# A change to a kernel

A Trainium2 kernel in raw Bass. Each change is traced through the code before it is run; then its result is given, and at the end why.

## The inputs

The reference program's inputs, by name, type and shape:

~~~text
L0_attn_x: float32 [8, 1024, 256]
L0_attn_Wq: float32 [16, 256, 16]
L0_attn_Wk: float32 [16, 256, 16]
L0_attn_Wv: float32 [16, 256, 16]
L0_ffn_Wg: float32 [256, 1024]
L0_ffn_bg: float32 [1024]
L0_ffn_Wu: float32 [256, 1024]
L0_ffn_bu: float32 [1024]
L0_ffn_Wd: float32 [1024, 256]
L0_ffn_bd: float32 [256]
L0_ffn_Wq: float32 [256, 512]
L0_ffn_keys: float32 [4, 64, 2, 64]
L0_ffn_down_embed: float32 [1024, 256]
L0_ffn_up_embed: float32 [1024, 256]
L1_attn_wq: float32 [128, 256]
L1_attn_wk: float32 [128, 256]
L1_attn_wv: float32 [128, 256]
L1_attn_wo: float32 [256, 128]
L1_ffn_Wm: float32 [256, 256]
L1_ffn_bm: float32 [256]
L1_ffn_expert_emb: float32 [32, 16]
L1_ffn_W1: float32 [16, 32, 128]
L1_ffn_b1: float32 [16, 128]
L1_ffn_W2: float32 [16, 128, 32]
L1_ffn_b2: float32 [16, 32]
L1_ffn_Wo: float32 [256, 256]
L1_ffn_bo: float32 [256]
~~~

## The kernel

This version passes the check below. Parts that the changes do not touch are left out, as marked.

~~~python
from contextlib import ExitStack
import numpy as np
import concourse.bass as bass
from concourse import mybir
F32 = mybir.dt.float32
BF16 = mybir.dt.bfloat16
F32R = mybir.dt.float32r
ALU = mybir.AluOpType
ACT = mybir.ActivationFunctionType
AX = mybir.AxisListType
P = 128
D = 256
DC = D // P
T = 1024
KT = T // P
BANK = 512
EPS = 1e-5
FAR = -1e30
def wait(engine, sem, value):
    if not isinstance(value, int) or value > 0:
        engine.wait_ge(sem, value)
# ... lines 22 to 26 left out
            def _(sp):
                for b in range(B):
                    sp.dma_start(X[:, KT * b:KT * (b + 1), :],
                                 x[b].rearrange("(t p) d -> p t d", p=P)).then_inc(loaded[b], 16)
                loads(sp)
            @block.gpsimd
            def _(pool):
                consts(pool)
            @block.vector
            def _(dve):
                for b in range(B):
                    dve.wait_ge(loaded[b], 16)
                    for t in range(KT):
                        tile_stats(nc, X, STATS, KT * b + t)
def tile_stats(nc, X, STATS, t):
    nc.vector.bn_stats(STATS[:, t, :], X[:, t, :])
def ln_scales(nc, STATS, MEAN, RS, tag, loads=None, consts=None):
# ... lines 44 to 50 left out
                def _(sp):
                    loads(sp)
            if consts is not None:
                @block.gpsimd
                def _(pool):
                    consts(pool)
# ... lines 57 to 80 left out
            def _(act):
                act.wait_ge(var_ready, 1)
                nc.scalar.activation(SD, VE, ACT.Sqrt).then_inc(sd_ready, 1)
def causal_attention(nc, x, X, STATS, MEAN, RS, B, Wq, Wk, Wv, ident, identb):
# ... lines 85 to 91 left out
    KR = len(PARTS_Q) * HS
    KW = 62
    KM = KW + 2
    SCALE = 1.0 / float(np.sqrt(D))
# ... lines 96 to 98 left out
    GROUPS = [(g, c, kt) for g in range(2) for c in range(2) for kt in range(4 * (c + 1))]
# ... lines 100 to 118 left out
        at = 6
# ... lines 120 to 141 left out
        total, spent, at, done = sum(w for _, w in pieces), 0.0, 0, 0.0
# ... lines 143 to 155 left out
        n, (g, c, _) = i // NG, GROUPS[i % NG]
# ... lines 157 to 168 left out
    with ExitStack() as ctx:
        def sb(name, shape, dt=F32):
            return ctx.enter_context(nc.sbuf_tensor(name, shape, dt))
        def sem(name):
            return ctx.enter_context(nc.semaphore(name))
# ... lines 174 to 178 left out
        XT = sb("xnT", [P, DC, T])
        V = sb("values", [P, 2, KT, HH * HV + 32 - HV])
        QS = sb("q_stack", [P, 2, NPAIR, T], F32R)
        KS = sb("k_stack", [P, 2, NPAIR, T], F32R)
        PT = sb("probsT", [P, NPT, G, BANK])
        PC = sb("split_parts", [P, 3, 2, BANK], F32R)
        XN = sb("xn", [P, 2, D])
        M2 = sb("maxima", [P, HH, 2 * KT])
        NM = sb("row_max", [P, 2, G * KT])
        MP = sb("max_parts", [G * KT, 2, P], F32R)
        OS = sb("outT", [P, 2, BANK])
        RZ = sb("recip_sum", [P, 4, G])
        WS = [PT[:, 0, i, :].rearrange("p (c f h d) -> p c f d h", c=DC, f=2, h=HH) for i in range(2)]
        ON = OS[:, :, 0:4 * G * HS].rearrange("p a (t j d) -> p a t j d", t=4, j=G)
        F = [ctx.enter_context(nc.psum_tensor(f"front{i}", [P, BANK], F32)) for i in range(3)]
        ST = [ctx.enter_context(nc.psum_tensor(f"scoresT{i}", [P, 2, BANK], F32)) for i in range(2)]
# ... lines 195 to 197 left out
        weights_in = sem("weights_in")
# ... lines 199 to 203 left out
        xn_ready = sem("xn_ready")
        front_done = sem("front_done")
        freed = {False: sem("front_free"), True: sem("front_free_act")}
# ... lines 207 to 216 left out
        pv_done = sem("pv_done")
# ... lines 218 to 247 left out
        block = ctx.enter_context(nc.Block())
# ... lines 249 to 296 left out
        def _(pool):
            for i in MASKED:
                pool.wait_ge(probs_ready, 2 * i + 2)
                at = first_query(*GROUPS[i % NG][1:])
                tile = PT[:, i % NPT, :, at:at + P]
                nc.gpsimd.affine_select(out=tile, in_=tile, compare_op=ALU.is_ge, fill=0.0, base=0,
                                        pattern=[[0, G], [1, P]], channel_multiplier=-1).then_inc(masked, 1)
# ... lines 304 to 312 left out
            def turn_x(k, n, t):
                pe.wait_ge(xn_ready, KT * (n // 2) + t + 1)
                bank_free(k)
                for c in range(DC):
                    mm = nc.tensor.transpose(F[k % 3][:, c * P:(c + 1) * P], XN[:, t % 2, c * P:(c + 1) * P], ident[:, :])
                mm.then_inc(front_done, 1)
# ... lines 319 to 409 left out
            def turn_x(k, n, t):
                act.wait_ge(front_done, k + 1)
                nc.scalar.activation(XT[:, :, t * P:(t + 1) * P], F[k % 3][:, 0:D].rearrange("p (c t) -> p c t", c=DC),
                                     ACT.Copy).then_inc(freed[True], 1)
            def values(k, n, q):
                if q == 0 and n >= 2:
                    act.wait_ge(pv_done, NG * (n - 1))
                act.wait_ge(front_done, k + 1)
                nc.scalar.activation(V[:, n % 2, 4 * q:4 * q + 4, 0:HH * HV].rearrange("p t (h d) -> p t h d", h=HH)[:, :, :, 0:HS],
                                     F[k % 3][:, :].rearrange("p (t h d) -> p t h d", t=4, h=HH), ACT.Copy)\
                  .then_inc(freed[True], 1)
            def project(k, n, u):
                at, uses = (4 * n + u) % 3, (4 * n + u) // 3
                wait(act, parts_stored[at], 16 * 3 * uses)
                act.wait_ge(front_done, k + 1)
                nc.scalar.activation(PC[:, at, 0, :], F[k % 3][:, :], ACT.Copy).then_inc(rounded, 1)
# ... lines 426 to 450 left out
            def norm(b, t):
                at = KT * b + t
                nc.vector.tensor_scalar(XN[:, t % 2, :], X[:, at, :], MEAN[:, at:at + 1], RS[:, at:at + 1],
                                        ALU.subtract, ALU.mult).then_inc(xn_ready, 1)
            def turn_x(k, n, t):
                if t == 0:
                    norm(n // 2, 0)
                    norm(n // 2, 1)
                if t + 2 < KT:
                    dve.wait_ge(front_done, k + 1)
                    norm(n // 2, t + 2)
            def project(k, n, u):
                dve.wait_ge(rounded, SPLITS.index(("p", n, u)) + 1)
                at = (4 * n + u) % 3
                nc.vector.tensor_tensor(PC[:, at, 1, :], F[k % 3][:, :], PC[:, at, 0, :].bitcast(F32), ALU.subtract)\
                  .then_inc(freed[False], 1)
# ... lines 467 to 511 left out
def expert_weights(nc, WQ, KY, DN, loaded, MT, DT, WQT, KB, ident):
    NK, _, H, KD = KY.shape
    NB = DN.shape[1]
# ... lines 515 to 575 left out
def expert_ffn(nc, X, STATS, MEAN, RS, B, Wg, bg, Wu, bu, Wd, bd, Wq, keys, down, up, ident):
    H, NK, _, KD = keys.shape
    NE = down.shape[0]
    NB = NE // P
# ... lines 580 to 583 left out
    TM = TT * P
# ... lines 585 to 587 left out
    with ExitStack() as ctx:
        def sb(name, shape, dt=F32):
            return ctx.enter_context(nc.sbuf_tensor(name, shape, dt))
        def sem(name):
            return ctx.enter_context(nc.semaphore(name))
# ... lines 593 to 601 left out
        XN = sb("xn0", [P, 2, D])
        XT = sb("xnT0", [P, 2, DC, TM])
        SM = sb("sims", [P, 2, TT, 2, H, NK])
        A = sb("pair_sums", [P, H, NE])
        S = sb("expert_weight", [P, TT, NE])
# ... lines 607 to 612 left out
        NMX = sb("neg_max", [P, TT * H])
        RZ = sb("recip_z", [P, TT * H])
        SUM = sb("weight_sum", [P, TT])
# ... lines 616 to 621 left out
        DN = early[:, sizes[2]:sizes[3]].rearrange("p (b d) -> p b d", b=NB)
# ... lines 623 to 643 left out
        weights_in = sem("weights0_in")
        ln_scales(nc, STATS, MEAN, RS, "f0", loads)
        expert_weights(nc, WQ, KY, DN, prep_in, MT, DT, WQT, KB, ident)
        R = [ctx.enter_context(nc.psum_tensor(f"dense{i}", [P, BANK], F32)) for i in range(4)]
        E = [ctx.enter_context(nc.psum_tensor(f"pair_exp{i}", [P, NE], F32)) for i in range(2)]
        biased = sem("biased")
        xn_ready = sem("xn0_ready")
        front_done = sem("front0_done")
        front_free = sem("front0_free")
# ... lines 653 to 666 left out
        w_ready = sem("w_ready")
        out_done = sem("out_done")
        out_free = sem("out_free")
        block = ctx.enter_context(nc.Block())
        def front_at(m, kind, t):
            return 2 * TT * m + TT * kind + t + 1
        def ring(m):
            units = []
# ... lines 675 to 680 left out
        def _(pe):
# ... lines 682 to 693 left out
            def turn_weights(bank, m, t, a):
                pe.wait_ge(s_ready, m + 1)
                for e in range(4):
                    mm = nc.tensor.transpose(bank[:, e * P:(e + 1) * P],
                                             S[:, t, (4 * a + e) * P:(4 * a + e + 1) * P], ident[:, :])
                mm.then_inc(st_done, 1)
            def consumed(unit):
                kind, m, t, a = unit
# ... lines 702 to 705 left out
            def ring_unit(m, j):
                units = ring(m)
# ... lines 708 to 711 left out
                kind, n, t, a = units[j]
# ... lines 713 to 770 left out
            for k in range(4 * TT):
                m, kind, t = k // (2 * TT), k // TT % 2, k % TT
# ... lines 773 to 803 left out
        def _(act):
# ... lines 805 to 826 left out
            def exps(m, t):
# ... lines 828 to 830 left out
                T = TT * m + t
# ... lines 832 to 852 left out
            for m in range(NM):
                units = ring(m)
# ... lines 855 to 863 left out
        def _(dve):
            dve.wait_ge(weights_in, ALL_IN)
            def norm(m, t):
# ... lines 867 to 870 left out
                at = TT * m + t
                nc.vector.tensor_scalar(XN[:, t % 2, :], X[:, at, :], MEAN[:, at:at + 1], RS[:, at:at + 1],
                                        ALU.subtract, ALU.mult).then_inc(xn_ready, 1)
            def top_sims(m, t):
                wait(dve, masked, H * TT * m)
                dve.wait_ge(front_free, front_at(m, 1, t))
# ... lines 877 to 879 left out
            def candidates(m):
                dve.drain()
# ... lines 882 to 884 left out
                dve.drain()
# ... lines 886 to 888 left out
            def less_max(m):
                dve.drain()
                nc.vector.tensor_scalar(NMX[:, :], T8[:, :, 0], -1.0, None, ALU.mult)
                nc.vector.tensor_tensor(TD[:, :, :], T8[:, :, :], T8[:, :, 0:1].to_broadcast([P, TT * H, TOPK]), ALU.subtract)
                dve.drain()
                dve.sem_inc(td_ready, 1)
            def hidden(m, f):
                dve.wait_ge(u_done, FB * m + f + 1)
                dve.wait_ge(dg_free, ND * m + NB + f + 1)
                nc.vector.scalar_tensor_tensor(out=HT[:, f, :], in0=R[2 + f % 2][:, :], scalar=buc[:, f:f + 1],
                                               in1=GS[:, f % 2, :], op0=ALU.add, op1=ALU.mult).then_inc(h_done, 1)
            def top_sum(m):
                dve.wait_ge(e8_ready, m + 1)
                nc.vector.tensor_reduce(RZ[:, :], E8[:, :, :], AX.X, ALU.add)
                dve.drain()
                nc.vector.reciprocal(RZ[:, :], RZ[:, :]).then_inc(rz_ready, 1)
                dve.wait_ge(rz_ready, m + 1)
            def mask(m, t, h):
                T = TT * m + t
                dve.wait_ge(e_ready, H * T + h + 1)
                nc.vector.scalar_tensor_tensor(out=E[h % 2][:, :], in0=A[:, h, :],
                                               scalar=T8[:, H * t + h, TOPK - 1:TOPK], in1=E[h % 2][:, :],
                                               op0=ALU.is_ge, op1=ALU.mult).then_inc(masked, 1)
            def sum_up(m, t, h):
                T = TT * m + t
                dve.wait_ge(masked, H * T + h + 1)
                if h == 1:
                    dve.wait_ge(s_begun, T + 1)
                else:
                    dve.wait_ge(summed, 3 * T + h - 1)
                nc.vector.scalar_tensor_tensor(out=S[:, t, :], in0=E[h % 2][:, :], scalar=RZ[:, H * t + h:H * t + h + 1],
                                               in1=S[:, t, :], op0=ALU.mult, op1=ALU.add,
                                               accum_out=SUM[:, t:t + 1] if h == H - 1 else None).then_inc(summed, 1)
# ... lines 922 to 926 left out
            def rest_to_last(m):
                dve.drain()
                nc.vector.tensor_scalar(SUM[:, :], SUM[:, :], -1.0, float(H), ALU.mult, ALU.add)
                dve.drain()
                nc.vector.tensor_tensor(S[:, :, NE - 1], S[:, :, NE - 1], SUM[:, :], ALU.add).then_inc(s_ready, 1)
            def weigh(m, t, a):
                dve.wait_ge(st_done, 2 * (TT * m + t) + a + 1)
                dve.wait_ge(dg_free, ND * m + NB)
                part = SD[:, 4 * a:4 * a + 4, t * P:(t + 1) * P]
                j = [u[1:] for u in ring(m)].index((m, t, a))
                nc.vector.tensor_tensor(part, R[j % 2][:, :].rearrange("p (e t) -> p e t", e=4), part, ALU.mult)\
                  .then_inc(w_ready, 1)
            def add(m, t):
                if t == 0:
                    dve.wait_ge(biased, m + 1)
                dve.wait_ge(out_done, TT * m + t + 1)
                nc.vector.tensor_tensor(X[:, TT * m + t, :], X[:, TT * m + t, :], R[2 + t % 2][:, 0:D], ALU.add)\
                  .then_inc(out_free, 1)
            def first_half(m):
# ... lines 946 to 948 left out
                for f in range(FB):
# ... lines 950 to 956 left out
                    if m + 2 < NM and f >= FB - 2:
                        norm(m + 2, f - (FB - 2))
            def second_half(m):
# ... lines 960 to 962 left out
                for t in range(TT):
                    weigh(m, t, 0)
                    weigh(m, t, 1)
                    if t:
                        add(m, t - 1)
                    if t == 1 and m + 2 < NM:
                        norm(m + 2, 2)
                        norm(m + 2, 3)
# ... lines 971 to 974 left out
                add(m, TT - 1)
                dve.drain()
                for t in range(TT):
                    tile_stats(nc, X, STATS, TT * m + t)
            for m in range(2):
                for t in range(TT):
                    norm(m, t)
            for t in range(TT):
                top_sims(0, t)
            candidates(0)
            for t in range(TT):
                top_pairs(0, t)
            less_max(0)
            for f in range(FB):
                hidden(0, f)
            top_sum(0)
            for t in range(TT):
                choose(0, t)
            rest_to_last(0)
            for t in range(TT):
                top_sims(1, t)
            candidates(1)
            for t in range(TT):
                top_pairs(1, t)
            less_max(1)
            norm(2, 0)
            norm(2, 1)
            second_half(0)
            for m in range(1, NM):
                first_half(m)
                second_half(m)
def rotation_tables(T, hd):
# ... lines 1007 to 1261 stand in the diff
    G = P // HD
    HC = D // P
    H = G * HC
    TT = 4
    TM = TT * P
    NM = B * KT // TT
    NU = HC * E
    NP = 2 * NU
    HPB = 3
    GE, GGROUPS = 4, 4
    NG = NU // GE
    with ExitStack() as ctx:
        def sb(name, shape, dt=F32):
            return ctx.enter_context(nc.sbuf_tensor(name, shape, dt))
        def sem(name):
            return ctx.enter_context(nc.semaphore(name))
        wm = sb("wm_sb", [P, DC, D])
        wo = sb("wo_sb", [P, HC, D])
        w1s = sb("w1_stack", [P, E, I], F32R)
        w2 = sb("w2_sb", [I, E, HD])
        embd = sb("emb_diag", [P, G, E])
        bmc = sb("bm_col", [P, HC])
        b1c = sb("b1_col", [I, E])
        b2c = sb("b2_col", [P, E])
        bor = sb("bo_rows", [P, D])
        XN = sb("xn2", [P, TT, D])
        XT = sb("xnT2", [P, DC, TM])
        HX = sb("slices", [P, HC, TM])
        PCH = sb("slice_parts", [P, HC, 2, TM], F32R)
        HS = sb("slice_stack", [P, 2, H, TM], F32R)
# ... lines 1292 to 1298 left out
        RZ = sb("gate_recip", [P, TT, H])
# ... lines 1300 to 1304 left out
        HP = [ctx.enter_context(nc.psum_tensor(f"hidden{i}", [P, 2, TM], F32)) for i in range(HPB)]
        OP = ctx.enter_context(nc.psum_tensor("expert_out", [P, TM], F32))
        MB = ctx.enter_context(nc.psum_tensor("misc_bank", [P, TM], F32))
# ... lines 1308 to 1315 left out
        w1_ready = sem("w1_ready")
        weights_in = sem("weights2_in")
        zeroed = sem("zeroed2")
        xn_ready = sem("xn2_ready")
# ... lines 1320 to 1336 left out
        for j in range(G):
            row = slice(HD * j, HD * (j + 1))
# ... lines 1339 to 1341 left out
        def loads(sp):
            sp.wait_ge(zeroed, 1)
            for dst, src in moves:
                sp.dma_start(dst, src, allow_slow_non_contiguous=True).then_inc(weights_in, 16)
        def consts(pool):
            nc.gpsimd.memset(embd[:, :, :], 0.0).then_inc(zeroed, 1)
        ln_scales(nc, STATS, MEAN, RS, "f1", loads, consts)
        block = ctx.enter_context(nc.Block())
        FRONT = [("n", 0), ("n", 1), ("x", 0), ("x", 1), ("x", 2), ("x", 3), ("h", 0), ("s", 0), ("h", 1), ("s", 1),
                 ("l", 0), ("m", 0), ("m", 1), ("d", 0), ("r", 0), ("k", 0), ("w", 0), ("g", 0)]
        ON_PE = "xhlg"
        FRONT_AT = dict(zip((0, 1, 2, 3, 4, 5, 6, 7, 8, 9, 10, 11, 12, 13, 18, 19, 20, 22), FRONT))
# ... lines 1354 to 1362 left out
        @block.sync
        def _(sp):
            def store_slices(m, par, c):
                sp.wait_ge(slices_ready, HC * m + c + 1)
                sp.dma_start(slice_d[par, :, c * P:(c + 1) * P, :].rearrange("s r t -> r s t"),
                             PCH[:, c, :, :].bitcast(F32)).then_inc(slices_stored[c], 16)
            def load_slices(m, par, c, s):
# ... lines 1370 to 1373 left out
            def store_gates(m, par):
                sp.wait_ge(misc_free, before(m) + 1)
                sp.dma_start(gate_d[par], GTS[:, :]).then_inc(gates_stored, 16)
# ... lines 1377 to 1410 left out
        def _(pe):
            pe.sem_inc(o_done, 2)
            pe.wait_ge(weights_in, ALL_IN)
            def turn_x(m, t, k):
                pe.wait_ge(xn_ready, TT * m + t + 1)
                pe.wait_ge(misc_free, k + 1)
                for c in range(DC):
                    mm = nc.tensor.transpose(MB[:, c * P:(c + 1) * P], XN[:, t, c * P:(c + 1) * P], ident[:, :])
                mm.then_inc(misc_done, 1)
            def project(m, h, k):
                pe.wait_ge(misc_free, k + 1)
                for c in range(DC):
                    mm = nc.tensor.matmul(MB[:, :], wm[:, c, h * P:(h + 1) * P], XT[:, c, :],
                                          start=(c == 0), stop=(c == DC - 1))
                mm.then_inc(misc_done, 1)
# ... lines 1426 to 1469 left out
            front = {"x": turn_x, "h": project, "l": logits, "g": turn_gates}
# ... lines 1471 to 1544 left out
        def _(dve):
# ... lines 1546 to 1548 left out
            def norm(m, half, _):
                for t in range(2 * half, 2 * half + 2):
                    nc.vector.tensor_scalar(XN[:, t, :], X[:, TT * m + t, :], MEAN[:, TT * m + t:TT * m + t + 1],
                                            RS[:, TT * m + t:TT * m + t + 1], ALU.subtract, ALU.mult).then_inc(xn_ready, 1)
            def turn_x(m, t, k):
                dve.wait_ge(misc_done, k + 1)
                nc.vector.tensor_copy(XT[:, :, t * P:(t + 1) * P], MB[:, 0:D].rearrange("p (c t) -> p c t", c=DC))\
                  .then_inc(misc_free, 1)
            def project(m, h, k):
                dve.wait_ge(misc_done, k + 1)
                wait(dve, slices_stored[h], 16 * m)
                nc.vector.tensor_scalar(HX[:, h, :], MB[:, :], bmc[:, h:h + 1], None, ALU.add)
                nc.vector.tensor_scalar(PCH[:, h, 0, :], MB[:, :], bmc[:, h:h + 1], None, ALU.add)\
                  .then_inc(misc_free, 1)
# ... lines 1563 to 1617 left out
            front = {"n": norm, "x": turn_x, "h": project, "s": split, "l": logits, "m": maxima, "d": less_max,
# ... lines 1619 to 1665 left out
def program(nc, a, out):
    B = a["L0_attn_x"].shape[0]
    NT = B * KT
    with ExitStack() as ctx:
        X = ctx.enter_context(nc.sbuf_tensor("x_tiles", [P, NT, D], F32))
        MEAN = ctx.enter_context(nc.sbuf_tensor("ln_mean", [P, NT], F32))
        RS = ctx.enter_context(nc.sbuf_tensor("ln_rstd", [P, NT], F32))
        STATS = ctx.enter_context(nc.sbuf_tensor("ln_stats", [P, NT, 6], F32))
        ident = ctx.enter_context(nc.sbuf_tensor("ident", [P, P], F32))
# ... lines 1675 to 1710 left out
~~~

## The check

Each version is built for the chip and then run in the instruction-level simulator with its race detector on. The run must end, and the outputs must be finite and agree with the reference within bounds. A version can fail by a data race, a semaphore race, a deadlock, NaN or inf, wrong values, a read of memory that it has not written, or a refusal by the build. The simulator fills memory that was never written with NaN and refuses most reads of bytes that still belong to an earlier tile.

## Change 1, to the kernel above

~~~diff
--- before.py
+++ after.py
@@ -1007,255 +1007,357 @@
     inv_freq = (1.0 / np.float32(10000.0) ** (np.arange(0, hd, 2, dtype=np.float32) / np.float32(hd))).astype(np.float32)
     ang = np.maximum(np.arange(T, dtype=np.float32) - 1, 0)[None, :] * inv_freq[:, None]
     cos, sin = np.cos(ang), np.sin(ang)
-    return (np.concatenate([cos, cos]).astype(np.float32), np.concatenate([-sin, sin]).astype(np.float32))
+    root = float(hd) ** -0.25
+    return ((root * np.concatenate([cos, cos])).astype(np.float32), (root * np.concatenate([-sin, sin])).astype(np.float32))
 def rotary_attention(nc, X, STATS, MEAN, RS, B, Wq, Wk, Wv, Wo, cos_d, sin_d, ident):
     HD = Wq.shape[0]
-    SCALE = 1.0 / float(np.sqrt(HD))
-    UNITS = [("x", t) for t in range(KT)] + [("v", 0), ("r", 0, 0, 0), ("v", 1)] + \
-            [("r", side, q, swapped) for side in range(2) for q in range(2) for swapped in range(2)][1:]
-    UPB = len(UNITS)
-    UNITS_AT = [range(0, 4), range(4, 8), range(8, 9), range(9, 11), range(11, 13), range(13, 14),
-                range(14, 16), range(16, 17), range(17, 18), range(0), range(0)]
+    half = HD // 2
+    NT = B * KT
+    GROUPS = [(4 * g, 4) for g in range(NT // 4 - 1)] + [(NT - 4, 2), (NT - 2, 1), (NT - 1, 1)]
+    GROUP_OF = [g for g, (_, size) in enumerate(GROUPS) for _ in range(size)]
+    PV_AT = {start + size + 1: g for g, (start, size) in enumerate(GROUPS)}
+    FRONT_FIRST = [("x", 0), ("x", 1), ("k", 0), ("q", 0), ("x", 2), ("x", 3), ("k", 1), ("q", 1)]
+    FRONT_AT = {0: [("x", 0), ("x", 1)], 2: [("k", 0), ("q", 0)], 3: [("v", 0)],
+                4: [("x", 2), ("x", 3)], 6: [("k", 1), ("q", 1)], 7: [("v", 1)]}
+    SIDES = "qk"
+    R_ORDER = [("k", 0), ("q", 0), ("k", 1), ("q", 1)]
+    def front_units(n):
+        b, t = divmod(n, KT)
+        units = [("v", 0, t)] if n < 2 else []
+        if b + 1 < B:
+            units = units + [(kind, b + 1, i) for kind, i in FRONT_AT.get(t, [])]
+        return units
+    def y_units(n):
+        if n - 1 not in PV_AT:
+            return []
+        start, size = GROUPS[PV_AT[n - 1]]
+        return [("y", start + i, min(2, size - i)) for i in range(0, size, 2)]
+    def turn_units(n):
+        return [("t", n - 1, i) for i in range(2)] if 1 <= n <= NT else []
+    STEPS = NT + 3
+    RING = [(kind, 0, i) for kind, i in FRONT_FIRST]
+    for n in range(STEPS):
+        RING = RING + y_units(n) + front_units(n) + turn_units(n)
+    PLACE = {unit: j for j, unit in enumerate(RING)}
     with ExitStack() as ctx:
         def sb(name, shape, dt=F32):
             return ctx.enter_context(nc.sbuf_tensor(name, shape, dt))
         def sem(name):
             return ctx.enter_context(nc.semaphore(name))
         RAW = sb("w_raw", [P, 4, D])
-        WT = sb("w_turned", [P, 5, DC, HD])
+        WT = sb("w_turned", [P, 3, DC, HD])
         WOT = sb("woT", [HD, D])
         COS = sb("cos_sb", [HD, T])
         SIN = sb("sin_sb", [HD, T])
-        XN = sb("xn1", [P, KT, D])
+        XN = sb("xn1", [P, 2, 2, D])
         XT = sb("xnT1", [P, DC, T])
-        QR = sb("q_turned", [HD, 2, T])
-        KR = sb("k_turned", [HD, 2, T])
-        RC = sb("rot_cos_part", [HD, BANK])
-        RSN = sb("rot_sin_part", [HD, BANK])
+        QK = sb("turned_qk", [HD, 2, 2, T])
+        RC = sb("rot_cos_part", [HD, 2, BANK])
+        SW = sb("swapped_part", [HD, 2, BANK])
         V = sb("values1", [P, 2, KT, HD])
         PQ = sb("probs", [P, 2, T])
-        PT = sb("probsT1", [P, 2, KT, P])
-        OT = sb("outT1", [HD, 2, P])
-        MX = sb("row_max1", [P, 2, 2])
-        NB = sb("neg_max1", [P, 2])
-        ZS = sb("row_sum", [P, 4])
-        RZ = sb("recip_sum1", [P, 4])
-        F = [ctx.enter_context(nc.psum_tensor(f"front1_{i}", [P, BANK], F32)) for i in range(2)]
-        SC = ctx.enter_context(nc.psum_tensor("scores1", [P, T], F32))
-        TP = ctx.enter_context(nc.psum_tensor("turned1", [P, KT, P], F32))
+        PT = sb("probsT1", [P, 2, KT, 4 * P])
+        OT = sb("outT1", [HD, 2, 4 * P])
+        NMX = sb("neg_max1", [P, 2])
+        ZS = sb("row_sum", [P, KT])
+        RZ = sb("recip_sum1", [P, KT])
+        R = [ctx.enter_context(nc.psum_tensor(f"ring1_{i}", [P, BANK], F32)) for i in range(3)]
+        SC = [ctx.enter_context(nc.psum_tensor(f"scores1_{i}", [P, T], F32)) for i in range(2)]
         OP = ctx.enter_context(nc.psum_tensor("pv1", [P, BANK], F32))
-        YP = ctx.enter_context(nc.psum_tensor("proj1", [P, BANK], F32))
-        weights_in = sem("weights1_in")
-        front_done = sem("front1_done")
-        front_free = sem("front1_free")
+        w_in = [sem(f"weight1_{n}_in") for n in "qkvo"]
+        rot_in = sem("rotation_in")
+        w_done = sem("w1_done")
+        w_ready = sem("w1_ready")
         xn_ready = sem("xn1_ready")
+        x_done = sem("x1_done")
+        xt_ready = sem("xt1_ready")
+        r_done = sem("r1_done")
+        rc_ready = sem("rc1_ready")
+        sw_ready = sem("sw1_ready")
+        sin_ready = sem("sin1_ready")
+        rope_ready = sem("rope1_ready")
+        v_done = sem("v1_done")
+        v_ready = sem("v1_ready")
         scores_done = sem("scores1_done")
         max_ready = sem("max1_ready")
         exp_done = sem("exp1_done")
-        turned_done = sem("turned1_done")
-        turned_act = sem("turned1_act")
-        turned_dve = sem("turned1_dve")
+        t_done = sem("t1_done")
+        pt_ready = sem("pt1_ready")
         pv_done = sem("pv1_done")
         ot_ready = sem("ot1_ready")
-        out_done = sem("out1_done")
+        y_done = sem("y1_done")
+        recip_ready = sem("recip1_ready")
         x_added = sem("x1_added")
         def loads(sp):
             for i, w in enumerate((Wq, Wk, Wv)):
-                sp.dma_start(RAW[0:HD, i, :], w).then_inc(weights_in, 16)
+                sp.dma_start(RAW[0:HD, i, :], w).then_inc(w_in[i], 16)
             sp.dma_start(RAW[:, 3, :].rearrange("p (a h) -> p a h", a=2), Wo.rearrange("(a p) h -> p a h", p=P))\
-              .then_inc(weights_in, 16)
-            sp.dma_start(COS[:, :], cos_d).then_inc(weights_in, 16)
-            sp.dma_start(SIN[:, :], sin_d).then_inc(weights_in, 16)
+              .then_inc(w_in[3], 16)
+            sp.dma_start(COS[:, :], cos_d).then_inc(rot_in, 16)
+            sp.dma_start(SIN[:, :], sin_d).then_inc(rot_in, 16)
         ln_scales(nc, STATS, MEAN, RS, "a1", loads)
         block = ctx.enter_context(nc.Block())
+        def bank_of(unit):
+            return R[PLACE[unit] % 3]
+        def x_count(b, i):
+            return 4 * b + i + 1
+        def r_count(kind, b, i):
+            return 4 * b + R_ORDER.index((kind, i)) + 1
+        def v_count(b, i):
+            return 2 * b + i + 1
+        def y_count(start):
+            return sum((size + 1) // 2 for s, size in GROUPS if s + size <= start) + \
+                (start - GROUPS[GROUP_OF[start]][0]) // 2 + 1
         @block.tensor
         def _(pe):
-            pe.sem_inc(turned_done, 2)
-            pe.sem_inc(pv_done, 2)
-            pe.sem_inc(out_done, 2)
-            pe.wait_ge(weights_in, 16 * 6)
+            def freed(unit):
+                if PLACE[unit] < 3:
+                    pe.wait_ge(w_ready, 4)
+                    return
+                kind, b, i = RING[PLACE[unit] - 3]
+                if kind == "x":
+                    pe.wait_ge(xt_ready, x_count(b, i))
+                elif kind in SIDES:
+                    pe.wait_ge(rc_ready, r_count(kind, b, i))
+                    pe.wait_ge(sw_ready, 2 * r_count(kind, b, i))
+                elif kind == "v":
+                    pe.wait_ge(v_ready, v_count(b, i))
+                elif kind == "t":
+                    pe.wait_ge(pt_ready, 2 * b + i + 1)
+                else:
+                    pe.wait_ge(x_added, b + i)
+            def turn_x(unit):
+                _, b, i = unit
+                freed(unit)
+                pe.wait_ge(xn_ready, x_count(b, i))
+                for k in range(2):
+                    for c in range(DC):
+                        mm = nc.tensor.transpose(bank_of(unit)[:, (DC * k + c) * P:(DC * k + c + 1) * P],
+                                                 XN[:, i % 2, k, c * P:(c + 1) * P], ident[:, :])
+                mm.then_inc(x_done, 1)
+            def project(unit):
+                kind, b, i = unit
+                freed(unit)
+                pe.wait_ge(xt_ready, x_count(b, 2 * i + 1))
+                for c in range(DC):
+                    mm = nc.tensor.matmul(bank_of(unit)[:, :], WT[:, SIDES.index(kind), c, :],
+                                          XT[:, c, i * BANK:(i + 1) * BANK], start=(c == 0), stop=(c == DC - 1))
+                mm.then_inc(r_done, 1)
+            def values(unit):
+                _, b, i = unit
+                freed(unit)
+                pe.wait_ge(xt_ready, x_count(b, 2 * i + 1))
+                for t in range(4):
+                    for c in range(DC):
+                        mm = nc.tensor.matmul(bank_of(unit)[:, t * P:(t + 1) * P],
+                                              XT[:, c, (4 * i + t) * P:(4 * i + t + 1) * P], WT[:, 2, c, :],
+                                              start=(c == 0), stop=(c == DC - 1))
+                mm.then_inc(v_done, 1)
+            def front(unit):
+                if unit[0] == "x":
+                    turn_x(unit)
+                elif unit[0] == "v":
+                    values(unit)
+                else:
+                    project(unit)
+            def scores(n):
+                b, t = divmod(n, KT)
+                pe.wait_ge(rope_ready, r_count("q", b, t // 4))
+                wait(pe, exp_done, n - 1)
+                for q in range(2):
+                    pe.wait_ge(rope_ready, r_count("k", b, q))
+                    mm = nc.tensor.matmul(SC[n % 2][:, q * BANK:(q + 1) * BANK], QK[:, 0, b % 2, t * P:(t + 1) * P],
+                                          QK[:, 1, b % 2, q * BANK:(q + 1) * BANK], start=True, stop=True)
+                mm.then_inc(scores_done, 1)
+            def turn_probs(unit):
+                _, n, i = unit
+                freed(unit)
+                pe.wait_ge(exp_done, n + 1)
+                for k in range(4):
+                    mm = nc.tensor.transpose(bank_of(unit)[:, k * P:(k + 1) * P],
+                                             PQ[:, n % 2, (4 * i + k) * P:(4 * i + k + 1) * P], ident[:, :])
+                mm.then_inc(t_done, 1)
+            def weighted_values(g):
+                start, size = GROUPS[g]
+                b = start // KT
+                pe.wait_ge(pt_ready, 2 * (start + size))
+                pe.wait_ge(v_ready, v_count(b, 1))
+                wait(pe, ot_ready, g)
+                for k in range(KT):
+                    mm = nc.tensor.matmul(OP[:, 0:size * P], V[:, b % 2, k, :], PT[:, g % 2, k, 0:size * P],
+                                          start=(k == 0), stop=(k == KT - 1))
+                mm.then_inc(pv_done, 1)
+            def out_projection(unit):
+                _, start, size = unit
+                g = GROUP_OF[start]
+                freed(unit)
+                pe.wait_ge(ot_ready, g + 1)
+                for i in range(size):
+                    at = start + i - GROUPS[g][0]
+                    mm = nc.tensor.matmul(bank_of(unit)[:, i * D:(i + 1) * D], OT[:, g % 2, at * P:(at + 1) * P],
+                                          WOT[:, :], start=True, stop=True)
+                mm.then_inc(y_done, 1)
             for i in range(4):
-                pe.wait_ge(front_free, i + 1)
+                pe.wait_ge(w_in[i], 16)
+                wait(pe, w_ready, i - 1)
                 for c in range(DC):
-                    mm = nc.tensor.transpose(F[i % 2][:, c * P:(c + 1) * P], RAW[:, i, c * P:(c + 1) * P], ident[:, :])
-                mm.then_inc(front_done, 1)
-            pe.wait_ge(front_free, 4 + 2)
-            def fill(b, u):
-                k = 4 + UPB * b + u
-                kind = UNITS[u][0]
-                bank = F[u % 2]
+                    mm = nc.tensor.transpose(R[i % 2][:, c * P:(c + 1) * P], RAW[:, i, c * P:(c + 1) * P], ident[:, :])
+                mm.then_inc(w_done, 1)
+            for kind, i in FRONT_FIRST:
+                front((kind, 0, i))
+            for n in range(STEPS):
+                if n < NT:
+                    scores(n)
+                for unit in y_units(n):
+                    out_projection(unit)
+                for unit in front_units(n):
+                    front(unit)
+                if n in PV_AT:
+                    weighted_values(PV_AT[n])
+                for unit in turn_units(n):
+                    turn_probs(unit)
+        @block.gpsimd
+        def _(pool):
+            def norm(b, i):
+                wait(pool, x_done, x_count(b, i) - 2)
+                for k in range(2):
+                    at = KT * b + 2 * i + k
+                    op = nc.gpsimd.tensor_scalar(XN[:, i % 2, k, :], X[:, at, :], MEAN[:, at:at + 1], RS[:, at:at + 1],
+                                                 ALU.subtract, ALU.mult)
+                op.then_inc(xn_ready, 1)
+            def rotate(kind, b, i):
+                n = r_count(kind, b, i)
+                tok = slice(i * BANK, (i + 1) * BANK)
+                pool.wait_ge(sw_ready, 2 * n)
+                nc.gpsimd.tensor_tensor(SW[:, n % 2, :], SW[:, n % 2, :], SIN[:, tok], ALU.mult).then_inc(sin_ready, 1)
+                pool.wait_ge(sin_ready, n)
+                pool.wait_ge(rc_ready, n)
+                nc.gpsimd.tensor_tensor(QK[:, SIDES.index(kind), b % 2, tok], RC[:, n % 2, :], SW[:, n % 2, :], ALU.add)\
+                  .then_inc(rope_ready, 1)
+            pool.wait_ge(rot_in, 32)
+            for i in range(2):
+                norm(0, i)
+            for kind, i in FRONT_FIRST[2:]:
                 if kind == "x":
-                    pe.wait_ge(xn_ready, KT * b + UNITS[u][1] + 1)
-                if u == KT:
-                    pe.wait_ge(front_free, k + 2)
-                pe.wait_ge(front_free, k + 1)
-                if kind == "x":
-                    t = UNITS[u][1]
-                    for c in range(DC):
-                        mm = nc.tensor.transpose(bank[:, c * P:(c + 1) * P], XN[:, t, c * P:(c + 1) * P], ident[:, :])
-                elif kind == "v":
-                    i = UNITS[u][1]
-                    for t in range(4):
-                        for c in range(DC):
-                            mm = nc.tensor.matmul(bank[:, t * P:(t + 1) * P],
-                                                  XT[:, c, (4 * i + t) * P:(4 * i + t + 1) * P], WT[:, 4, c, :],
-                                                  start=(c == 0), stop=(c == DC - 1))
+                    norm(0, i)
                 else:
-                    _, side, q, swapped = UNITS[u]
-                    for c in range(DC):
-                        mm = nc.tensor.matmul(bank[:, :], WT[:, 2 * side + swapped, c, :],
-                                              XT[:, c, q * BANK:(q + 1) * BANK], start=(c == 0), stop=(c == DC - 1))
-                mm.then_inc(front_done, 1)
-            def tiles(b, par, last):
-                pe.wait_ge(front_free, 4 + UPB * (b + 1) + 2)
-                for t in range(KT + 2):
-                    n = KT * b + t
-                    if t < KT:
-                        pe.wait_ge(exp_done, n + 1)
-                        for q in range(2):
-                            nc.tensor.matmul(SC[:, q * BANK:(q + 1) * BANK], QR[:, par, t * P:(t + 1) * P],
-                                             KR[:, par, q * BANK:(q + 1) * BANK], start=True, stop=True)\
-                              .then_inc(scores_done, 1)
-                    if 1 <= t <= KT:
-                        pe.wait_ge(exp_done, n + 1)
-                        pe.wait_ge(turned_act, n)
-                        pe.wait_ge(turned_dve, n)
-                        for k in range(KT):
-                            mm = nc.tensor.transpose(TP[:, k, :], PQ[:, (t - 1) % 2, k * P:(k + 1) * P], ident[:, :])
-                        mm.then_inc(turned_done, 1)
-                    if t >= 2:
-                        pe.wait_ge(ot_ready, n)
-                        pe.wait_ge(x_added, n - 1)
-                        nc.tensor.matmul(YP[:, 0:D], OT[:, t % 2, :], WOT[:, :], start=True, stop=True)\
-                          .then_inc(out_done, 1)
-                    if 1 <= t <= KT:
-                        pe.wait_ge(turned_act, n + 1)
-                        pe.wait_ge(turned_dve, n + 1)
-                        pe.wait_ge(ot_ready, n)
-                        for k in range(KT):
-                            mm = nc.tensor.matmul(OP[:, 0:P], V[:, par, k, :], PT[:, (t - 1) % 2, k, :],
-                                                  start=(k == 0), stop=(k == KT - 1))
-                        mm.then_inc(pv_done, 1)
-                    if not last:
-                        for u in UNITS_AT[t]:
-                            fill(b + 1, u)
-            for u in range(UPB):
-                fill(0, u)
-            if B > 2:
-                with pe.Fori(0, B // 2 - 1) as i:
-                    tiles(2 * i, 0, False)
-                    tiles(2 * i + 1, 1, False)
-            tiles(B - 2, 0, False)
-            tiles(B - 1, 1, True)
+                    rotate(kind, 0, i)
+            for n in range(NT):
+                for kind, b, i in front_units(n):
+                    if kind == "x":
+                        norm(b, i)
+                    elif kind in SIDES:
+                        rotate(kind, b, i)
         @block.scalar
         def _(act):
-            act.sem_inc(exp_done, 1)
-            act.sem_inc(turned_act, 1)
-            act.sem_inc(ot_ready, 1)
-            with act.Fori(0, B) as b:
-                for t in range(KT + 1):
-                    n = KT * b + t
-                    if t >= 1:
-                        act.wait_ge(turned_done, n + 2)
-                        act.wait_ge(pv_done, n)
-                        nc.scalar.activation(PT[:, (t - 1) % 2, 0:KT // 2, :], TP[:, 0:KT // 2, :], ACT.Copy)\
-                           .then_inc(turned_act, 1)
-                    if t < KT:
-                        act.wait_ge(max_ready, n + 1)
-                        act.wait_ge(turned_done, n + 1)
-                        nc.scalar.activation(PQ[:, t % 2, :], SC[:, :], ACT.Exp, bias=NB[:, t % 2:t % 2 + 1],
-                                             scale=SCALE, accum_out=ZS[:, t % 4:t % 4 + 1]).then_inc(exp_done, 1)
-                    if t >= 1:
-                        act.wait_ge(pv_done, n + 2)
-                        act.wait_ge(out_done, n)
-                        nc.scalar.activation(OT[:, (t - 1) % 2, :], OP[:, 0:P], ACT.Copy).then_inc(ot_ready, 1)
+            def swap(kind, b, i):
+                n = r_count(kind, b, i)
+                bank = bank_of((kind, b, i))
+                act.wait_ge(r_done, n)
+                wait(act, rope_ready, n - 2)
+                nc.scalar.activation(SW[0:half, n % 2, :], bank[half:HD, :], ACT.Copy).then_inc(sw_ready, 1)
+                nc.scalar.activation(SW[half:HD, n % 2, :], bank[0:half, :], ACT.Copy).then_inc(sw_ready, 1)
+            def exps(n):
+                act.wait_ge(max_ready, n + 1)
+                wait(act, t_done, 2 * (n - 1))
+                nc.scalar.activation(PQ[:, n % 2, :], SC[n % 2][:, :], ACT.Exp, bias=NMX[:, n % 2:n % 2 + 1],
+                                     accum_out=ZS[:, n % KT:n % KT + 1]).then_inc(exp_done, 1)
+            def keep_turned(unit):
+                _, n, i = unit
+                g = GROUP_OF[n]
+                at = n - GROUPS[g][0]
+                act.wait_ge(t_done, 2 * n + i + 1)
+                wait(act, pv_done, g - 1)
+                nc.scalar.activation(PT[:, g % 2, 4 * i:4 * i + 4, at * P:(at + 1) * P],
+                                     bank_of(unit)[:, :].rearrange("p (k q) -> p k q", k=4), ACT.Copy)\
+                  .then_inc(pt_ready, 1)
+            def keep_product(g):
+                size = GROUPS[g][1]
+                act.wait_ge(pv_done, g + 1)
+                wait(act, y_done, y_count(GROUPS[g - 2][0] + GROUPS[g - 2][1] - 1) if g >= 2 else 0)
+                nc.scalar.activation(OT[:, g % 2, 0:size * P], OP[:, 0:size * P], ACT.Copy).then_inc(ot_ready, 1)
+            for kind, i in FRONT_FIRST:
+                if kind in SIDES:
+                    swap(kind, 0, i)
+            for n in range(STEPS):
+                for unit in front_units(n):
+                    if unit[0] in SIDES:
+                        swap(*unit)
+                if n < NT:
+                    exps(n)
+                if n in PV_AT:
+                    keep_product(PV_AT[n])
+                for unit in turn_units(n):
+                    keep_turned(unit)
         @block.vector
         def _(dve):
-            dve.sem_inc(front_free, 2)
-            dve.sem_inc(turned_dve, 1)
-            dve.sem_inc(x_added, 1)
-            dve.wait_ge(weights_in, 16 * 6)
-            half = HD // 2
+            def turn_weights(i):
+                dve.wait_ge(w_done, i + 1)
+                src = R[i % 2][:, 0:D]
+                if i < 2:
+                    nc.vector.tensor_copy(WT[:, i, :, 0:half], src.rearrange("p (c h two) -> p c h two", c=DC, two=2)[:, :, :, 0])
+                    nc.vector.tensor_copy(WT[:, i, :, half:HD], src.rearrange("p (c h two) -> p c h two", c=DC, two=2)[:, :, :, 1])\
+                      .then_inc(w_ready, 1)
+                else:
+                    dst = WT[:, 2, :, :] if i == 2 else WOT[:, :].rearrange("p (c h) -> p c h", c=DC)
+                    nc.vector.tensor_copy(dst, src.rearrange("p (c h) -> p c h", c=DC)).then_inc(w_ready, 1)
+            def keep_x(b, i):
+                dve.wait_ge(x_done, x_count(b, i))
+                nc.vector.tensor_copy(XT[:, :, 2 * i * P:2 * (i + 1) * P].rearrange("p c (k t) -> p k c t", k=2),
+                                      bank_of(("x", b, i))[:, :].rearrange("p (k c t) -> p k c t", k=2, c=DC))\
+                  .then_inc(xt_ready, 1)
+            def cosine(kind, b, i):
+                n = r_count(kind, b, i)
+                dve.wait_ge(r_done, n)
+                wait(dve, rope_ready, n - 2)
+                nc.vector.tensor_tensor(RC[:, n % 2, :], bank_of((kind, b, i))[:, :], COS[:, i * BANK:(i + 1) * BANK],
+                                        ALU.mult).then_inc(rc_ready, 1)
+            def keep_values(b, i):
+                dve.wait_ge(v_done, v_count(b, i))
+                nc.vector.tensor_copy(V[:, b % 2, 4 * i:4 * i + 4, :],
+                                      bank_of(("v", b, i))[:, :].rearrange("p (t h) -> p t h", t=4)).then_inc(v_ready, 1)
+            def front(unit):
+                if unit[0] == "x":
+                    keep_x(*unit[1:])
+                elif unit[0] == "v":
+                    keep_values(*unit[1:])
+                else:
+                    cosine(*unit)
+            def row_max(n):
+                dve.wait_ge(scores_done, n + 1)
+                nc.vector.tensor_reduce(NMX[:, n % 2:n % 2 + 1], SC[n % 2][:, :], AX.X, ALU.max, negate=True)\
+                  .then_inc(max_ready, 1)
+            def add(unit):
+                _, start, size = unit
+                z = slice(start % KT, start % KT + size)
+                dve.wait_ge(exp_done, start + size)
+                nc.vector.reciprocal(RZ[:, z], ZS[:, z]).then_inc(recip_ready, 1)
+                dve.wait_ge(y_done, y_count(start))
+                dve.wait_ge(recip_ready, y_count(start))
+                for i in range(size):
+                    n = start + i
+                    nc.vector.scalar_tensor_tensor(out=X[:, n, :], in0=bank_of(unit)[:, i * D:(i + 1) * D],
+                                                   scalar=RZ[:, n % KT:n % KT + 1], in1=X[:, n, :],
+                                                   op0=ALU.mult, op1=ALU.add).then_inc(x_added, 1)
+            def stats(unit):
+                _, start, size = unit
+                for n in range(start, start + size):
+                    dve.wait_ge(x_added, n + 1)
+                    tile_stats(nc, X, STATS, n)
             for i in range(4):
-                dve.wait_ge(front_done, i + 1)
-                if i < 2:
-                    src = F[i % 2][:, 0:D].rearrange("p (c h two) -> p c h two", c=DC, two=2)
-                    nc.vector.tensor_copy(WT[:, 2 * i, :, 0:half], src[:, :, :, 0])
-                    nc.vector.tensor_copy(WT[:, 2 * i, :, half:HD], src[:, :, :, 1])
-                    nc.vector.tensor_copy(WT[:, 2 * i + 1, :, 0:half], src[:, :, :, 1])
-                    nc.vector.tensor_copy(WT[:, 2 * i + 1, :, half:HD], src[:, :, :, 0]).then_inc(front_free, 1)
-                else:
-                    dst = WT[:, 4, :, :] if i == 2 else WOT[:, :].rearrange("p (c h) -> p c h", c=2)
-                    nc.vector.tensor_copy(dst, F[i % 2][:, 0:D].rearrange("p (c h) -> p c h", c=DC)).then_inc(front_free, 1)
-            def norm(b, t):
-                nc.vector.tensor_scalar(XN[:, t, :], X[:, KT * b + t, :], MEAN[:, bass.ds(KT * b + t, 1)],
-                                        RS[:, bass.ds(KT * b + t, 1)], ALU.subtract, ALU.mult).then_inc(xn_ready, 1)
-            def empty(b, par, u):
-                dve.wait_ge(front_done, 4 + UPB * b + u + 1)
-                kind = UNITS[u][0]
-                bank = F[u % 2]
-                if kind == "x":
-                    t = UNITS[u][1]
-                    nc.vector.tensor_copy(XT[:, :, t * P:(t + 1) * P],
-                                          bank[:, 0:D].rearrange("p (c t) -> p c t", c=DC)).then_inc(front_free, 1)
-                elif kind == "v":
-                    i = UNITS[u][1]
-                    nc.vector.tensor_copy(V[:, par, 4 * i:4 * i + 4, :], bank[:, :].rearrange("p (t h) -> p t h", t=4))\
-                      .then_inc(front_free, 1)
-                else:
-                    _, side, q, swapped = UNITS[u]
-                    tok = slice(q * BANK, (q + 1) * BANK)
-                    if not swapped:
-                        nc.vector.tensor_tensor(RC[:, :], bank[:, :], COS[:, tok], ALU.mult).then_inc(front_free, 1)
-                    else:
-                        nc.vector.tensor_tensor(RSN[:, :], bank[:, :], SIN[:, tok], ALU.mult)
-                        dve.drain()
-                        nc.vector.tensor_tensor((QR, KR)[side][:, par, tok], RC[:, :], RSN[:, :], ALU.add)\
-                          .then_inc(front_free, 1)
-                        dve.drain()
-            def tiles(b, par, last):
-                for t in range(KT + 2):
-                    n = KT * b + t
-                    if not last:
-                        for u in UNITS_AT[t]:
-                            if u < KT:
-                                norm(b + 1, u)
-                    if t < KT:
-                        for q in range(2):
-                            dve.wait_ge(scores_done, 2 * n + q + 1)
-                            nc.vector.tensor_reduce(MX[:, t % 2, q:q + 1], SC[:, q * BANK:(q + 1) * BANK], AX.X, ALU.max)
-                        dve.drain()
-                        nc.vector.tensor_scalar(NB[:, t % 2:t % 2 + 1], MX[:, t % 2, 0:1], MX[:, t % 2, 1:2], -SCALE,
-                                                ALU.max, ALU.mult).then_inc(max_ready, 1)
-                    if 1 <= t <= KT:
-                        dve.wait_ge(turned_done, n + 2)
-                        dve.wait_ge(pv_done, n)
-                        nc.vector.tensor_copy(PT[:, (t - 1) % 2, KT // 2:KT, :], TP[:, KT // 2:KT, :])\
-                          .then_inc(turned_dve, 1)
-                    if t >= 2:
-                        z = slice((t - 2) % 4, (t - 2) % 4 + 1)
-                        dve.wait_ge(out_done, n + 1)
-                        dve.wait_ge(exp_done, n)
-                        nc.vector.reciprocal(RZ[:, z], ZS[:, z])
-                        dve.drain()
-                        nc.vector.scalar_tensor_tensor(out=X[:, KT * b + (t - 2), :], in0=YP[:, 0:D], scalar=RZ[:, z],
-                                                       in1=X[:, KT * b + (t - 2), :], op0=ALU.mult, op1=ALU.add)\
-                          .then_inc(x_added, 1)
-                        dve.drain()
-                        tile_stats(nc, X, STATS, KT * b + (t - 2))
-                    if not last:
-                        for u in UNITS_AT[t]:
-                            empty(b + 1, 1 - par, u)
-            for t in range(KT):
-                norm(0, t)
-            for u in range(UPB):
-                empty(0, 0, u)
-            if B > 2:
-                with dve.Fori(0, B // 2 - 1) as i:
-                    tiles(2 * i, 0, False)
-                    tiles(2 * i + 1, 1, False)
-            tiles(B - 2, 0, False)
-            tiles(B - 1, 1, True)
+                turn_weights(i)
+            dve.wait_ge(rot_in, 32)
+            for kind, i in FRONT_FIRST:
+                front((kind, 0, i))
+            for n in range(STEPS):
+                if n < NT:
+                    row_max(n)
+                for unit in y_units(n):
+                    add(unit)
+                for unit in front_units(n):
+                    front(unit)
+                for unit in y_units(n):
+                    stats(unit)
 def mixture_ffn(nc, X, STATS, MEAN, RS, B, Wm, bm, emb, W1, b1, W2, b2, Wo, bo, out, ident):
     HD, E = emb.shape
     I = W1.shape[2]
~~~

### Trace

1. The hunks, in order.
- `rotation_tables`: both tables are scaled by `root = hd**-0.25`, and `SCALE` goes.
- Schedule: `GROUPS`, `PV_AT`, `FRONT_AT`, `RING` and `PLACE` replace `UNITS`. The loops are unrolled over `STEPS = NT + 3`.
- SBUF: `WT` has 3 parts, `XN` is [P,2,2,D], `QK` joins q and k, and `RC`/`SW` are doubled. `PT`/`OT` hold four tiles; `NMX`, `ZS` and `RZ` are new or resized.
- PSUM: `R` x3, `SC` x2, `OP`.
- Semaphores: one per weight DMA, `rot_in`, and one per product.
- PE: ring, scores, turns, grouped PV, output projection. Pool: `norm`, `rotate`. ACT: `swap`, `exps`, `keep_turned`, `keep_product`. DVE: weights, `keep_x`, `cosine`, `keep_values`, `row_max`, `add`, `stats`.

2. Space. PSUM takes 3 banks for `R`, 2 x 2 for `SC` and 1 for `OP`: 8 of 8. The new SBUF tensors come to about 104 KiB per partition (`PT` 32, `QK` 16), far from the limit even with `X` added.

3. Arithmetic. Rows are permuted even-then-odd by `turn_weights`. `SW[0:half]` takes `bank[half:HD]` and the other half is the reverse, so x*cos + swapped*[-sin, sin] is the old rotation. Each side carries hd^-1/4, so the product carries hd^-1/2; `Exp` with no scale and bias `NMX = -max` matches the old softmax.

4. Weights. PE waits `w_in[i]` at 16, one DMA per semaphore, and `w_ready >= i - 1` before reusing `R[i % 2]`. For i=2 the value is 1 (bank 0 emptied), for i=3 it is 2. Places 0..2 of the ring wait `w_ready >= 4`. The `rot_in` wait is the full 32 of two DMAs.

5. Ring start. Places: x0 0, x1 1, k0 2, q0 3, x2 4, x3 5, k1 6, q1 7. q0 uses bank 0 after `xt_ready >= 1`; x2 uses bank 1 after `xt_ready >= 2`; x3 uses bank 2 after k0's `rc_ready >= 1` and `sw_ready >= 2`. Both readers of k0 are covered.

6. `XN` slots. `norm(0,2)` waits `x_done >= 1`, so slot 0 was read; `norm(1,0)` waits 5-2=3, which is x(0,2). Only the second pool instruction increments. Each Q7 core takes the instructions in turn, and completion needs all eight cores, so the first has also finished by then. Pool reads no PSUM here.

7. `XT` is single. Does x(1,0) overwrite what v(0,1) still needs? Step 0 runs v(0,0), x(1,0), x(1,1). Those x units write tokens 0..511, while v(0,1) at step 1 reads 512..1023. `keep_x(1,0)` follows `keep_values(0,0)` on DVE, which waited `v_done >= 1`. x(1,2) comes at step 4, after v(0,1). Later batches have v(b,0) at t=3 and v(b,1) at t=7, before the matching writes.

8. Rotation slots. For n=3, `swap` and `cosine` wait `rope_ready >= 1`, and rotate 1 was the last reader of slot 1. In `rotate`, the in-place product is followed by `pool.wait_ge(sin_ready, n)` and `rc_ready >= n`, so the pool's read-after-write has its own wait. `QK` for batch 2 is written from step 10; batch 0's scores ended at step 7 on PE, before the project whose `r_done` starts the chain.

9. Scores. Step n waits `exp_done >= n - 1`, so exps(n-2) has left `SC[n % 2]` and `NMX[n % 2]`. `exps(n)` waits `t_done >= 2(n-1)`, so both turns of tile n-2 have read `PQ`. `ZS[n % KT]` at n=8: `row_max(8)` follows `add` of step 6, which waited on `recip_ready`, and `exps(8)` waits `max_ready >= 9`.

10. Groups. For group 0, tile 3 is turned at step 4, PV is at step 5 with `pt_ready >= 8`, and y is at step 6. `PT[g % 2]` is rewritten after `pv_done >= g - 1`, `OP` after `ot_ready >= g`, and `OT` after the last projection of g-2. `y_count(3)` = 0 + 3//2 + 1 = 2, the two y units of group 0. The tail groups start at NT-4, NT-2 and NT-1, with PV at NT-1, NT and NT+1 and y at NT, NT+1 and NT+2. The last step is NT+2, so nothing is dropped. `y_count` rises by one per unit there too, which also matches `recip_ready`.

11. `V`. V[0] is rewritten by `keep_values(2,0)` at step 11. Batch 0's last PV is step 9, and DVE waited for its y at step 10. That chain is complete.

12. Deadlock, step 6: the ring order is y, y, k1, q1, t, t. The first y waits on step 4's second turn; k1 waits on step 5's second turn. q1 waits on the first y, freed by DVE's `add`, which needs only `exp_done >= 2` and `y_done`. ACT's `swap` precedes `exps(6)`, but no front unit needs `exps(6)`. Turning tile 5 needs `exp_done >= 6`, given by step 5. There is no cycle. The last steps contain no fronts.

13. `add` and `stats`: `reciprocal` is fenced by `recip_ready`, and each `tile_stats` by `x_added >= n + 1`. `norm(b+1, ...)` reads `X` before the scores of that batch, so before its `add`. `freed` for a y unit waits start+size, both halves.

14. One bank, two readers. `swap` waits `r_done >= n` and reads `bank[half:HD]`; `cosine` waits the same value and reads the whole bank. For n=1 nothing orders them. The Trainium skill's PSUM page says ScalarE and VectorE reading one bank and quadrant together collide on silicon, even read against read. Neither access writes the bank, so no byte depends on their order. Whether the race detector counts two reads as a bank conflict is not decided by the printed lines. This is the one open hazard.

15. Operands. `swap` starts its operands at partitions 0 and 64 with 64 partitions each, and is one-input. The four-dim copy in `keep_x` has partition as dim 0. The grouped matmul is at most 512 columns, one bank. Sequential `start=True` groups in one bank are each finished before the next begins.

16. Weighing. Data, slot and semaphore chains all close. The riskiest new access is the paired read of a k/q bank by `swap` and `cosine`. Its reuse is closed by `pe.wait_ge(rc_ready, ...)` and `pe.wait_ge(sw_ready, 2 * ...)`, but the mutual read overlap is not ordered. With no writer involved, a pass is the likelier forecast, and a bank conflict report is the main alternative.

Verdict before the run: it passes the check (chance of passing: 62 in 100).

### Result

The version failed with a data race.

~~~text
PsumBankConflict: PSUM bank conflict (core 0): Activation READ(ring1_2) and the earlier DVE READ(ring1_2) both use PSUM bank 2, partitions 64-95, and nothing orders them: the earlier instruction is DVE instruction #3669 and engine Activation is only synchronized with DVE instructions through #3668.
Prior Instruction I-30849 : DVE TensorTensor wait:S[r1_done]>=1 out=[dt.float32@rot_cos_part_set+512:[[1024, 128], [1, 512]]] in=[dt.float32@ring1_2_set:[[512, 128], [1, 512]], dt.float32@cos_sb_set:[[1024, 128], [1, 512]]] op=AluOpType.mult  update:S[rc1_ready]++1
Current Instruction I-30096 : ACT Activation wait:S[r1_done]>=1 out=[dt.float32@swapped_part_set+512:[[1024, 64], [1, 512]]] in=[dt.float32@ring1_2_set+32768:[[512, 64], [1, 512]], 0, 1, 0] func=ActivationFunctionType.Copy  update:S[sw1_ready]++1
~~~

## Trying a fix

Step 14 found it: DVE instruction #3669 is `cosine` and the Activation is the first copy of `swap`, both after `r_done` >= 1 on k0 in `ring1_2`, overlapping at partitions 64-95. The two readers need an order, and `cosine` can wait for both `sw_ready` increments.

~~~diff
--- before.py
+++ after.py
@@ -1311,4 +1311,5 @@
                 dve.wait_ge(r_done, n)
                 wait(dve, rope_ready, n - 2)
+                dve.wait_ge(sw_ready, 2 * n)
                 nc.vector.tensor_tensor(RC[:, n % 2, :], bank_of((kind, b, i))[:, :], COS[:, i * BANK:(i + 1) * BANK],
                                         ALU.mult).then_inc(rc_ready, 1)
~~~

Both copies of unit n have raised `sw_ready` to 2n before `cosine` reads the bank, and PE reuses it only after `rc_ready`. The new edge could deadlock, but ACT's `swap` needs only `r_done`, an older rotation, and work from earlier steps; DVE does its `row_max` and `add` before the fronts. The other banks have one reader or the `max_ready` order. A fault hidden behind this stop is the main risk. Chance of passing: 85 in 100.

The patched version passed the check.

The run confirms that ordering the two readers clears the report; the patched version was not run on a chip. The patch cures the fault for every k and q unit and gives up the overlap of `swap` and `cosine`. "The other banks have one reader or the `max_ready` order" is false: q0 in `ring1_0` has both readers, which the new wait also orders. PE's `sw_ready` wait is now implied by `rc_ready`.

## Why change 1 failed

By the Trainium skill's PSUM page, different engines may not use one bank and quadrant together, reads included. A chip can be harmed too: ScalarE-read with VectorE-read was measured to raise `PSUM_COLLISION`, with mostly wrong data read. Whether these two reads meet in time on a chip was not tried. Before the change, `empty` on DVE made both rotation products and ACT read no `F` bank.

The trace in hindsight. Step 14 found the exact pair and was right that "For n=1 nothing orders them". It then went wrong with "Neither access writes the bank, so no byte depends on their order": the PSUM page it cited also says colliding readers mostly get wrong data. It left open whether the race detector counts two reads; the run shows that it does.

Step 16 carried this into a forecast of a pass, with "With no writer involved". The printed waits decided it: they closed the bank's reuse by PE and left its two readers unordered. Splitting the rotation's reads of the bank over two engines created the pair. Step 12's bank dependencies hold, and they are what the added wait relies on to stay free of a deadlock.

To carry over. When a change gives two engines the same PSUM bank and quadrant to read after one `done` semaphore, look for a wait that orders the two readers themselves; waits that protect only the bank's next write leave a read-against-read collision open.
